# A change to a kernel

A Trainium2 kernel in raw Bass. Each change is traced through the code before it is run; then its result is given, and at the end why.

## The inputs

From the reference program:

~~~python
kernel_name = 'mk_conv_attn_hybrid_d2_conv_nchw256_r2_dcbaa4'
~~~

The reference program's inputs, by name, type and shape:

~~~text
x: float32 [4, 128, 32, 32]
L0_conv_Wq: float32 [16, 128]
L0_conv_bq: float32 [16]
L0_conv_Wk: float32 [16, 128]
L0_conv_bk: float32 [16]
L0_conv_Wv: float32 [128, 128]
L0_conv_bv: float32 [128]
L0_conv_gamma: float32 [1]
L1_attn_qkv_w: float32 [128, 2048]
L1_attn_qkv_b: float32 [2048]
L1_attn_lunchbox: float32 [128, 32]
L1_attn_proj_w: float32 [1024, 128]
L1_attn_proj_b: float32 [128]
L1_ffn_router_w: float32 [8, 128]
L1_ffn_w1: float32 [8, 341, 128]
L1_ffn_w2: float32 [8, 128, 341]
L1_ffn_w3: float32 [8, 341, 128]
~~~

## The kernel

This version passes the check below. Parts that the changes do not touch are left out, as marked.

~~~python
from contextlib import ExitStack
import concourse.bass as bass
from concourse import mybir
ALU = mybir.AluOpType
ACT = mybir.ActivationFunctionType
AX_X = mybir.AxisListType.X
F32 = mybir.dt.float32
F32R = mybir.dt.float32r
BF16 = mybir.dt.bfloat16
I32 = mybir.dt.int32
P = 128
C_IDENT = 0
# ... lines 13 to 15 left out
C_TILE = 145
# ... lines 17 to 22 left out
class Uses:
    def __init__(self, filled, drained, total, **first):
        self.filled, self.drained, self.total, self.first = filled, drained, total, first
    def before(self, i, use, n=0):
        return i * self.total + (self.first[use] + n + 1)
    def after(self, i, use, n=0):
        return i * self.total + (self.first[use] + n + 2)
    def full(self, i, use, n=0):
        return i * self.total + (self.first[use] + n + 1)
def conv_attn_moe_kernel(nc, x, cst, tri, tokid, pad_ids, wqk, bqk, wvT, bvB, gammaB, wq, bq, lunch, wvD, bvD, wp, bpB,
                         routerT, w13, w2T, out):
    IMAGES, C, N = x.shape
    TILES = N // P
    TOKENS = IMAGES * N
    DQK = 16
    STACK = 4 * DQK
    HEADS = wp.shape[1]
    EXPERTS = routerT.shape[1]
    HID2 = w13.shape[2]
    HID = HID2 // 2
    CHUNK = -(-HID // 3)
    REGION = TOKENS
    FFN_TILES = 2 * TOKENS // P + EXPERTS
# ... lines 46 to 50 left out
    assert GROUPS % 2 == 1
    AHEAD = 6
    H13 = 170
    W_A = HID2 // 2 + 1
# ... lines 55 to 60 stand in the diff
    with ExitStack() as ctx:
        def sb(name, shape, dt=F32):
            return ctx.enter_context(nc.sbuf_tensor(name + "_sb", shape, dt))
        def psum(name, shape):
            return ctx.enter_context(nc.psum_tensor(name, shape, F32))
        def sem(name):
            return ctx.enter_context(nc.semaphore(name))
# ... lines 68 to 70 left out
        wvT_s = sb("wvT_s", [P, C])
        vec_s = sb("vec_s", [P, 2])
        bvB_s = sb("bvB_s", [P, C])
        wq_s = sb("wq_s", [P, HEADS * P])
# ... lines 75 to 88 stand in the diff
        qk_sum = sb("qk_sum", [P, N])
        qk_hi = sb("qk_hi", [P, N], F32R)
        q_stack = sb("q_stack", [STACK + 2, N], F32R)
        k_stack = sb("k_stack", [STACK + 2, N], F32R)
        gbv = sb("gbv", [P, C])
        v_ext = sb("v_ext", [P, TILES, VCOLS])
        xt = sb("xt", [P, TILES, C])
# ... lines 96 to 101 left out
        t1 = sb("t1", [P, TILES, C])
        stats = sb("stats", [P, TILES, 6])
        mean_var = sb("mean_var", [P, TILES, 2])
        var_eps = sb("var_eps", [P, TILES])
        minus_half = sb("minus_half", [P, TILES])
        rstd = sb("rstd", [P, TILES])
        ln1 = sb("ln1", [P, TILES, C])
# ... lines 109 to 123 stand in the diff
        ln2 = sb("ln2", [P, TILES, C])
        small = sb("small", [P, 8, TILES])
        logit = sb("logit", [P, TILES, EXPERTS])
        prob = sb("prob", [P, TILES, EXPERTS])
# ... lines 128 to 132 left out
        both = sb("both", [P, TILES, EXPERTS], BF16)
# ... lines 134 to 176 left out
        y_out = [place_of[:, 4 * h:4 * h + 4, :].rearrange("p n c -> p (n c)") for place_of in (t1, ln1, ln2, xt) for h in range(2)]
        bank_a = [psum(f"bank_a{h}", [P, 512]) for h in range(2)]
        bank_s = [psum(f"bank_s{h}", [P, N]) for h in range(2)]
        bank_c = [psum(f"bank_c{h}", [P, 512]) for h in range(2)]
        loaded = {n: sem(f"{n}_loaded") for n in ("cst", "wqk", "wv", "attn", "router", "w2", "tok")}
        x_loaded, w13_loaded, w13_parts = sem("x_loaded"), sem("w13_loaded"), sem("w13_parts")
# ... lines 183 to 209 stand in the diff
        ids_ready, placed = sem("ids_ready"), sem("placed")
        slot_ready = sem("slot_ready")
        gathered = [sem(f"gathered{k}") for k in range(SLOTS8)]
        scattered = [sem(f"scattered{k}") for k in range(SLOTS8)]
        x_turned, x_hi_ready, x_lo_ready = sem("x_turned"), sem("x_hi_ready"), sem("x_lo_ready")
        h13_ready, silu_ready, hidden_ready = sem("h13_ready"), sem("silu_ready"), sem("hidden_ready")
# ... lines 216 to 222 stand in the diff
                for j in range(groups * SLOTS8):
                    tile(first + j, j % SLOTS8, j)
            begin(0, 1)
            body(0, 1)
            for g in range((GROUPS - 3) // 2):
                begin(g * 2 + 1, 2)
# ... lines 229 to 237 stand in the diff
        def gathered_value(t, k):
            return (t - k) * (16 // SLOTS8) + 16
        scattered_value = gathered_value
        ident = cst_s[:, C_IDENT:C_IDENT + P]
        block = ctx.enter_context(nc.Block())
        @block.sync
        def _(sp):
            sp.dma_start(xc[:], x[0]).then_inc(x_loaded, 16)
            sp.dma_start(wqk_s[:], wqk).then_inc(loaded["wqk"], 16)
            sp.dma_start(vec_s[:, 0:1], bqk).then_inc(loaded["wqk"], 16)
            sp.dma_start(vec_s[:, 1:2], gammaB).then_inc(loaded["wqk"], 16)
            sp.dma_start(cst_s[:], cst).then_inc(loaded["cst"], 16)
            sp.dma_start(tri_s[:], tri).then_inc(loaded["cst"], 16)
            sp.dma_start(wvT_s[:], wvT).then_inc(loaded["wv"], 16)
            sp.dma_start(bvB_s[:], bvB).then_inc(loaded["wv"], 16)
            for dst, src in ((wq_s, wq), (bq_s, bq), (lunch_s, lunch), (wvD_s, wvD), (bvD_s, bvD), (wp_raw, wp), (bpB_s, bpB)):
                sp.dma_start(dst if dst is wp_raw else dst[:], src).then_inc(loaded["attn"], 16)
# ... lines 255 to 279 left out
            for h in range(HALVES):
                for k in range(2):
                    rows = y_dram[k * TOKENS + h * HALF:k * TOKENS + (h + 1) * HALF, :]
# ... lines 283 to 288 left out
        def _(pe):
            def mm(bank, lhsT, rhs, start=True, stop=True):
                return nc.tensor.matmul(bank, lhsT, rhs, start=start, stop=stop)
# ... lines 292 to 324 left out
            def scores_by_key(i, m):
# ... lines 326 to 333 left out
                last.then_inc(s.filled, 1)
            def weigh_values(i, n):
                if n == 0:
                    for s in S:
                        pe.wait_ge(s.drained, s.after(i, "scores", TILES // 2 - 1))
                c = Cb[n % 2]
                pe.wait_ge(c.drained, c.before(i, "pv", n // 2))
# ... lines 341 to 343 left out
                last.then_inc(c.filled, 1)
            def turn_half(bank, src, h):
                for j in range(4):
                    last = nc.tensor.transpose(bank[:, j * C:(j + 1) * C], src[:, 4 * h + j, :], ident)
                return last
            def turn_ln1(i, h):
# ... lines 350 to 386 stand in the diff
                turn_half(bank_a[h], ln2, h).then_inc(A[h].filled, 1)
            def route(i, h):
                if h == 0:
                    pe.wait_ge(A[0].drained, A[0].before(*routed(A[0], i, "route")))
                pe.wait_ge(A[h].drained, A[h].after(*routed(A[h], i, "ln2")))
                for n in range(4 * h, 4 * h + 4):
                    last = mm(bank_a[0][:, n * EXPERTS:(n + 1) * EXPERTS], lnT[:, n * P:(n + 1) * P], routerT_s[:])
                if h == 1:
                    last.then_inc(A[0].filled, 1)
            def rank(i):
                pe.wait_ge(gate_step, i * GATE_STEPS + BOTH_STEP)
                pe.wait_ge(S[0].drained, S[0].before(*routed(S[0], i, "rank")))
                W = TILES * EXPERTS
                flat = both[:].rearrange("p n e -> p (n e)")
                mm(bank_s[0][:, 0:W], tri_s[:, 0:P], flat, stop=False)
                for n in range(1, TILES):
                    mm(bank_s[0][:, n * EXPERTS:W], tri_s[:, P:2 * P], flat[:, 0:W - n * EXPERTS], start=False, stop=False)
                for n in range(TILES):
# ... lines 405 to 412 stand in the diff
                for n in range(TILES):
# ... lines 414 to 419 stand in the diff
                    if not first and n == 4:
                        for h in range(2):
                            route(i - 1, h)
                if not last:
# ... lines 424 to 454 stand in the diff
            project_xt(0)
            pe.wait_ge(loaded["wv"], 32)
            project_v(0)
# ... lines 458 to 464 stand in the diff
            image(0, first=True)
            for i in range(1, IMAGES - 1):
                image(i)
            image(IMAGES - 1, last=True)
            for h in range(2):
                turn_ln2(IMAGES - 1, h)
                route(IMAGES - 1, h)
            rank(IMAGES - 1)
            def turn_x(t, k):
                at_least(pe, x_lo_ready, t - 1)
                pe.wait_ge(gathered[k], gathered_value(t, k))
                nc.tensor.transpose(bank_a[k % 2][:, 0:P], x_rows[k], ident).then_inc(x_turned, 1)
            def hidden13(t, k, e):
# ... lines 478 to 480 left out
                for h, cols in enumerate((slice(0, W_A), slice(W_A, HID2))):
                    dst = bank_s[k % 2][:, H13 + cols.start:H13 + cols.stop]
# ... lines 483 to 491 left out
            def result(t, k, e):
                pe.wait_ge(hiddenT_ready, t + 1)
                at_least(pe, y_kept, t)
                for c in range(3):
                    rows = min(CHUNK, HID - c * CHUNK)
# ... lines 497 to 540 left out
        def _(act):
            def stack_sums(i):
                for h in range(2):
                    act.wait_ge(A[h].filled, A[h].full(i, "qk"))
                    act.wait_ge(stack_step, i * STACK_STEPS + 1)
                    nc.scalar.activation(qk_sum[:, h * HALF:(h + 1) * HALF], bank_a[h][:, :], ACT.Identity,
                                         bias=vec_s[:, 0:1]).then_inc(A[h].drained, 1)
            def keep_xt(i):
                for h in range(2):
                    if not isinstance(i, int) or i > 0:
                        act.wait_ge(Cb[h].drained, Cb[h].after(i - 1, "pv", K - 1))
                    act.wait_ge(A[h].filled, A[h].full(i, "xt"))
                    nc.scalar.copy(xt[:, 4 * h:4 * h + 4, :], bank_a[h][:, :].rearrange("p (n c) -> p n c", c=C)).then_inc(A[h].drained, 1)
            def max_rows(i):
                for h in range(2):
                    act.wait_ge(A[h].filled, A[h].full(i, "rows"))
                    nc.scalar.copy(q_stack[STACK:STACK + 2, h * HALF:(h + 1) * HALF],
                                   bank_a[h][STACK:STACK + 2, :]).then_inc(A[h].drained, 1)
            def exps(i, m):
                s = S[m % 2]
                act.wait_ge(s.filled, s.full(i, "scores", m // 2))
                nc.scalar.activation(probs[:, m, :], bank_s[m % 2][:, :], ACT.Exp, scale=DQK ** -0.5).then_inc(s.drained, 1)
            def split_w13(part):
                act.wait_ge(w13_loaded, 16)
# ... lines 565 to 580 stand in the diff
            def gate_exps(i):
                act.wait_ge(gate_step, i * GATE_STEPS + SECOND_STEP)
                nc.scalar.activation(prob[:].rearrange("p n e -> p (n e)"), logit[:].rearrange("p n e -> p (n e)"), ACT.Exp)
                nc.scalar.activation(second[:], lesser[:], ACT.Exp).then_inc(exp_ready, 1)
            def image(i, first=False, last=False):
                if not first:
                    for h in range(2):
                        keep_ln2T(i - 1, h)
                    gate_exps(i - 1)
                if not last:
# ... lines 591 to 603 stand in the diff
            image(0, first=True)
            for i in range(1, IMAGES - 1):
                image(i)
            image(IMAGES - 1, last=True)
            keep_ln2T(IMAGES - 1, 0)
            split_w13(slice(0, 4 * HID2))
# ... lines 610 to 612 left out
            def silu(t, k):
                act.wait_ge(h13_ready, t + 1)
                at_least(act, hidden_ready, t - 1)
                nc.scalar.activation(silu1[k % 2], bank_s[k % 2][:, H13:H13 + HID], ACT.Silu).then_inc(silu_ready, 1)
# ... lines 617 to 642 left out
        def _(dve):
            V = nc.vector
            def step(ins, s, start, n):
                ins.then_inc(s, 1)
                dve.wait_ge(s, start + n)
            def bcast_e(ap):
                return ap.unsqueeze(2).broadcast_to([P, TILES, EXPERTS])
            def make_stacks(i):
                s0 = i * STACK_STEPS + 1
# ... lines 652 to 654 left out
                for k, (dst, lo) in enumerate(((q_stack, 0), (k_stack, STACK))):
                    rows = slice(lo, lo + STACK)
# ... lines 657 to 664 left out
            def row_max(i, n):
                for h in range(2):
                    dve.wait_ge(A[h].filled, A[h].full(i, "scores", n))
                    V.reduce_max(row_max2[:, n, h:h + 1], bank_a[h][:, :], AX_X).then_inc(A[h].drained, 1)
            def negate_max(i):
                s0 = i * MAX_STEPS
                for h in range(2):
                    dve.wait_ge(A[h].drained, A[h].after(i, "scores", TILES - 1))
                step(V.tensor_reduce(neg_max[:], row_max2[:], AX_X, ALU.max, negate=True), max_step, s0, 1)
                step(V.tensor_copy(neg_max_hi[:], neg_max[:]), max_step, s0, 2)
                V.tensor_copy(max_cols[:, :, STACK], neg_max_hi[:].bitcast(F32)).then_inc(max_step, 1)
                V.tensor_tensor(max_cols[:, :, STACK + 1], neg_max[:], neg_max_hi[:].bitcast(F32), ALU.subtract).then_inc(max_step, 1)
            def attended(i, n):
                c = Cb[n % 2]
                dve.wait_ge(c.filled, c.full(i, "pv", n // 2))
                s0 = (i * TILES) + n
                V.reciprocal(rden[:, n:n + 1], bank_c[n % 2][:, C:VCOLS]).then_inc(den_ready, 1)
                dve.wait_ge(den_ready, s0 + 1)
# ... lines 683 to 689 stand in the diff
                V.tensor_scalar(var_eps[:, tiles], mean_var[:, tiles, 1], eps, None, ALU.add).then_inc(norm_step, 1)
            def normalise(i, src, dst, tiles, which):
                dve.wait_ge(rstd_ready, i * 4 + (which + 1))
                for n in range(tiles.start, tiles.stop):
                    last = V.tensor_scalar(dst[:, n, :], src(n), mean_var[:, n, 0:1], rstd[:, n:n + 1], ALU.subtract, ALU.mult)
                last.then_inc(norm_step, 1)
            def t1_stats(i, n):
                c = Cb[n % 2]
                dve.wait_ge(c.drained, c.after(i, "pv", n // 2))
                last = V.bn_stats(stats[:, n, :], t1[:, n, :])
# ... lines 700 to 740 stand in the diff
            def gate_chain(i, from_step):
                done = [from_step]
                def at(ins):
                    done[0] += 1
                    step(ins, gate_step, i * GATE_STEPS, done[0])
                return at
            def shift_logits(i):
                at = gate_chain(i, 0)
                psl = bank_a[0][:, 0:TILES * EXPERTS].rearrange("p (n e) -> p n e", e=EXPERTS)
                dve.wait_ge(A[0].filled, A[0].full(*routed(A[0], i, "route")))
                at(V.tensor_reduce(mx, psl, AX_X, ALU.max))
                V.tensor_tensor(logit[:], psl, bcast_e(mx), ALU.subtract).then_inc(A[0].drained, 1)
                dve.wait_ge(A[0].drained, A[0].after(*routed(A[0], i, "route")))
# ... lines 754 to 779 left out
            def keep_ranks(i):
                at = gate_chain(i, BOTH_STEP)
                W = TILES * EXPERTS
                dve.wait_ge(exp_ready, i + 1)
                dve.wait_ge(S[0].filled, S[0].full(*routed(S[0], i, "rank")))
                at(V.tensor_tensor(logit[:], bank_s[0][:, 0:W].rearrange("p (n e) -> p n e", e=EXPERTS),
                                   base[:].unsqueeze(1).broadcast_to([P, TILES, EXPERTS]), ALU.add))
                V.tensor_tensor(base[:], bank_s[0][:, W:W + EXPERTS], base[:], ALU.add).then_inc(S[0].drained, 1)
            def set_slots(i):
# ... lines 789 to 791 left out
                at(V.tensor_reduce(slot_f, pick[:].rearrange("p k n e -> p (k n) e"), AX_X, ALU.add))
                dve.wait_ge(tok_step, i + 1)
                at(V.tensor_copy(slots[:], slot_f))
            def image(i, first=False, last=False):
                half_a, half_b, t1_tile = slice(0, 4), slice(4, 8), lambda n: t1[:, n, :]
                for n in range(TILES):
# ... lines 798 to 803 stand in the diff
                        norm_vars(i, half_a, 0, 1e-5)
                    if n == 5:
                        if not first:
                            shift_logits(i - 1)
                        normalise(i, t1_tile, ln1, half_a, 0)
                    if n == 6 and not first:
                        pick_first(i - 1)
                t1_stats(i, TILES - 1)
                norm_vars(i, half_b, 4, 1e-5)
                if not first:
                    pick_second(i - 1)
                normalise(i, t1_tile, ln1, half_b, 1)
                if not last:
# ... lines 817 to 837 stand in the diff
            for bank in (*A, *S, *Cb):
                dve.sem_inc(bank.drained, 1)
            for s, by in ((stack_step, 1), (tok_step, 1), (ln2_stored, 16)):
                dve.sem_inc(s, by)
            dve.wait_ge(loaded["wqk"], 48)
            dve.wait_ge(loaded["cst"], 32)
            dve.wait_ge(loaded["wv"], 32)
            V.tensor_scalar(gbv[:], bvB_s[:], vec_s[:, 1:2], None, ALU.mult).then_inc(consts_made, 1)
# ... lines 846 to 851 left out
            dve.wait_ge(loaded["attn"], 16 * 7)
            V.tensor_scalar(nbq[:], bq_s[:], float(N), None, ALU.mult).then_inc(heads_made, 1)
            V.tensor_reduce(lunch_sum[:], lunch_s[:], AX_X, ALU.add).then_inc(setup, 1)
            V.tensor_copy(base[:], cst_s[:, C_BASE:C_BASE + EXPERTS]).then_inc(setup, 1)
            dve.wait_ge(setup, 2)
            V.tensor_scalar(lunch_sum[:], lunch_sum[:], float(max(P, lunch.shape[1])) ** -0.5, None, ALU.mult).then_inc(heads_made, 1)
            V.tensor_reduce(wp_sum[:], wp_raw.rearrange("p k c -> p c k"), AX_X, ALU.add).then_inc(heads_made, 1)
# ... lines 859 to 868 stand in the diff
            pick_first(IMAGES - 1)
            pick_second(IMAGES - 1)
            def ready_token(t, k):
                V.tensor_scalar(tok_slot[:, k:k + 1], ids[:, bass.ds(t, 1)], TOKENS - 1, None, ALU.bitwise_and).then_inc(slot_ready, 1)
# ... lines 873 to 882 left out
            dve.wait_ge(S[0].filled, S[0].full(*routed(S[0], IMAGES - 1, "rank")))
# ... lines 884 to 893 left out
            expert, before, row = (tile_at[:, k:k + 1] for k in range(3))
# ... lines 895 to 934 left out
            tiles = cst_s[0:1, C_TILE:C_TILE + FFN_TILES]
# ... lines 936 to 975 left out
            def add_first(h):
# ... lines 977 to 981 left out
                last.then_inc(y_added, 1)
            def keep_out(h):
                dve.wait_ge(y_turned, h + 1)
                V.tensor_copy(y_out[h], bank_a[h % 2][:, :]).then_inc(out_kept, 1)
# ... lines 986 to 990 left out
        @block.gpsimd
        def _(pool):
            G = nc.gpsimd
# ... lines 994 to 1008 stand in the diff
            pool.wait_ge(loaded["attn"], 16 * 7)
            pool.wait_ge(loaded["tok"], 16)
# ... lines 1011 to 1022 stand in the diff
                    rstds(i, which)
            image(0, first=True)
            for i in range(1, IMAGES):
                image(i)
            for k, part in enumerate((slice(0, 4 * HID2), slice(4 * HID2, W13))):
                pool.wait_ge(w13_parts, k + 1)
                G.tensor_tensor(w13_lo[:, part], w13_raw[:, part], w13_hi[:, part].bitcast(F32), ALU.subtract).then_inc(w13_low, 1)
# ... lines 1030 to 1039 stand in the diff
                    gather(t + AHEAD, (k + AHEAD) % SLOTS8)
                scatter(t, k)
            pool.wait_ge(ids_stored, 16 * 2 * TILES * (IMAGES - 1))
            pool.wait_ge(ln2_stored, 16 * IMAGES + 16)
            pool.wait_ge(rows_ready, 1)
            G.indirect_dma_start(ids_rows[:], None, ids_dram.rearrange("(a b) c -> a (b c)", b=P),
                                 bass.IndirectOffsetOnAxis(ap=tile_row[0:FFN_TILES, :], axis=0)).then_inc(ids_loaded, 16)
# ... lines 1047 to 1050 left out
def host_layout(np, ml, d):
# ... lines 1052 to 1054 left out
    tiles = n // P
# ... lines 1056 to 1060 left out
    ident = np.eye(P, dtype=np.float32)
# ... lines 1062 to 1072 left out
    rows = np.arange(P)
# ... lines 1074 to 1114 left out
~~~

## The check

Each version is built for the chip and then run in the instruction-level simulator with its race detector on. The run must end, and the outputs must be finite and agree with the reference within bounds. A version can fail by a data race, a semaphore race, a deadlock, NaN or inf, wrong values, a read of memory that it has not written, or a refusal by the build. The simulator fills memory that was never written with NaN and refuses most reads of bytes that still belong to an earlier tile.

## Change 1, to the kernel above

~~~diff
--- before.py
+++ after.py
@@ -55,6 +55,8 @@
     SLOTS = pad_ids.shape[0] * pad_ids.shape[1]
     HALF = N // 2
     VCOLS = C + 1
+    RING = 4
+    PAIRS = HEADS // 2
     ids_dram = nc.dram_tensor("ids_dram", [SLOTS, 1], I32, kind="Internal").ap()
     ln2_dram = nc.dram_tensor("ln2_dram", [TOKENS, C], F32, kind="Internal").ap()
     y_dram = nc.dram_tensor("y_dram", [RESULTS, C], F32, kind="Internal").ap()
@@ -75,14 +77,16 @@
         bq_s = sb("bq_s", [P, HEADS])
         lunch_s = sb("lunch_s", [P, lunch.shape[1]])
         wvD_s = sb("wvD_s", [P, HEADS, C])
+        wv_hi = sb("wv_hi", [P, HEADS * C], F32R)
+        wv_lo = sb("wv_lo", [P, HEADS * C], F32R)
         bvD_s = sb("bvD_s", [P, HEADS])
         wp_hi = sb("wp_hi", [P, HEADS, C], F32R)
         wp_lo = sb("wp_lo", [P, HEADS, C], F32R)
         bpB_s = sb("bpB_s", [P, C])
         routerT_s = sb("routerT_s", [P, EXPERTS])
-        weights = sb("weights", [P, 2 * HEADS * HEADS * C])
-        weff_hi, weff_lo = (weights[:, k * HEADS * HEADS * C:(k + 1) * HEADS * HEADS * C].bitcast(F32R)
-                            .rearrange("p (k h c) -> p k h c", h=HEADS, c=C) for k in range(2))
+        weights = sb("weights", [P, 2 * EXPERTS * HID2])
+        vh_hi, vh_lo = (weights[:, k * RING * N:(k + 1) * RING * N].bitcast(F32R)
+                        .rearrange("p (h n) -> p h n", n=N) for k in range(2))
         W13 = EXPERTS * HID2
         w13_hi, w13_lo = (weights[:, k * W13:(k + 1) * W13].bitcast(F32R) for k in range(2))
         xc = sb("xc", [P, N])
@@ -109,15 +113,17 @@
         lnT = sb("lnT", [P, N])
         lnT_hi = sb("lnT_hi", [P, N], F32R)
         lnT_lo = sb("lnT_lo", [P, N], F32R)
+        outT = lnT
+        def by_stride(half, h):
+            return half[:].rearrange("c (k p) -> c p k", k=HEADS)[:, h * (P // 2):(h + 1) * (P // 2), :]
         ln1_sum = sb("ln1_sum", [P, 2])
         nbq = sb("nbq", [P, HEADS])
         lunch_sum = sb("lunch_sum", [P, 1])
         qsum = sb("qsum", [P, HEADS])
         g_head = sb("g_head", [P, HEADS])
-        g_wv = qk_hi[:].bitcast(F32).rearrange("p (h c) -> p h c", c=C)
-        g_wv_hi = sb("g_wv_hi", [P, HEADS, C], F32R)
-        g_wv_lo = sb("g_wv_lo", [P, HEADS, C], F32R)
         g_bv = sb("g_bv", [P, HEADS])
+        bp_col = sb("bp_col", [P, 1])
+        out_bias = sb("out_bias", [P, HEADS])
         wp_sum = sb("wp_sum", [P, C])
         t2 = sb("t2", [P, IMAGES * TILES, C])
         wp_raw = t2[:, (IMAGES - 1) * TILES:IMAGES * TILES, :]
@@ -183,27 +189,28 @@
         ids_cleared = sem("ids_cleared")
         consts_made, pool_made = sem("consts_made"), sem("pool_made")
         K = TILES // 2
-        A = [Uses(sem("a_filled0"), sem("a_drained0"), 6 + TILES, qk=0, xt=1, v=2, scores=3, rows=3 + TILES, ln2=4 + TILES, route=5 + TILES),
-             Uses(sem("a_filled1"), sem("a_drained1"), 5 + TILES, qk=0, xt=1, v=2, scores=3, rows=3 + TILES, ln2=4 + TILES)]
-        S = [Uses(sem("s_filled0"), sem("s_drained0"), K + 1 + HEADS // 2, scores=0, rank=K, weff=K + 1),
-             Uses(sem("s_filled1"), sem("s_drained1"), K + HEADS // 2, scores=0, weff=K)]
+        A = [Uses(sem("a_filled0"), sem("a_drained0"), 7 + TILES, qk=0, xt=1, v=2, scores=3, rows=3 + TILES, turned=4 + TILES, ln2=5 + TILES, route=6 + TILES),
+             Uses(sem("a_filled1"), sem("a_drained1"), 6 + TILES, qk=0, xt=1, v=2, scores=3, rows=3 + TILES, turned=4 + TILES, ln2=5 + TILES)]
+        S = [Uses(sem("s_filled0"), sem("s_drained0"), K + 1 + HEADS // 2, scores=0, rank=K, vh=K + 1),
+             Uses(sem("s_filled1"), sem("s_drained1"), K + HEADS // 2, scores=0, vh=K)]
         Cb = [Uses(sem("c_filled0"), sem("c_drained0"), K + 3, pv=0, ln1=K, qsum=K + 1, attn=K + 2),
-              Uses(sem("c_filled1"), sem("c_drained1"), K + 2, pv=0, ln1=K, attn=K + 1)]
+              Uses(sem("c_filled1"), sem("c_drained1"), K + 3, pv=0, ln1=K, bias=K + 1, attn=K + 2)]
         def routed(bank, i, use):
             past = isinstance(i, int) and i == IMAGES - 1
-            first = bank.first["ln2" if "ln2" in bank.first else "rank"]
+            first = bank.first["turned" if "turned" in bank.first else "rank"]
             return i + 1, use, -first if past else 0
         stack_step, max_step = sem("stack_step"), sem("max_step")
         norm_step, gate_step = sem("norm_step"), sem("gate_step")
         rstd_ready, exp_ready = sem("rstd_ready"), sem("exp_ready")
         ln2_stored, ids_stored = sem("ln2_stored"), sem("ids_stored")
-        STACK_STEPS, MAX_STEPS, NORM_STEPS, GATE_STEPS = 3, 4, 24, 23
+        STACK_STEPS, MAX_STEPS, NORM_STEPS, GATE_STEPS = 3, 4, 16, 23
         LN1_STEP, SECOND_STEP, BOTH_STEP, SLOT_STEP = 8, 6, 11, 15
-        LN2_STEP = (20, 24)
-        G_STEP = (13, 16)
-        setup, den_ready, tok_step, bias_added = sem("setup"), sem("den_ready"), sem("tok_step"), sem("bias_added")
-        heads_made, weff_high, lnT_split = sem("heads_made"), sem("weff_high"), sem("lnT_split")
-        MAX_BESIDE = [[0], [1], [2], [3], [4], [5], [6], [7]]
+        LN2_STEP = (12, 16)
+        setup, den_ready, tok_step = sem("setup"), sem("den_ready"), sem("tok_step")
+        heads_made, vh_high, lnT_high, lnT_low, sums_ready = sem("heads_made"), sem("vh_high"), sem("lnT_high"), sem("lnT_low"), sem("sums_ready")
+        wv_turned, wv_high, g_step, bias_ready = sem("wv_turned"), sem("wv_high"), sem("g_step"), sem("bias_ready")
+        G_STEPS = 3
+        MAX_BESIDE = [[], [], [0], [1], [2], [3], [4, 5], [6, 7]]
         table_ready, table_step = sem("table_ready"), sem("table_step")
         rows_ready, ids_loaded, ids_exact, ids_turned = sem("rows_ready"), sem("ids_loaded"), sem("ids_exact"), sem("ids_turned")
         w13_low = sem("w13_low")
@@ -216,7 +223,7 @@
         hidden_turned, hiddenT_ready = sem("hidden_turned"), sem("hiddenT_ready")
         y_ready, y_kept = sem("y_ready"), sem("y_kept")
         y_loaded = [sem(f"y_loaded{h}") for h in range(HALVES)]
-        y_added, y_scaled, y_turned, waits_passed = sem("y_added"), sem("y_scaled"), sem("y_turned"), sem("waits_passed")
+        y_added, y_scaled, y_turned = sem("y_added"), sem("y_scaled"), sem("y_turned")
         out_kept, out_stored = sem("out_kept"), sem("out_stored")
         def experts_loop(eng, tile, begin=lambda group, groups: None):
             def body(first, groups):
@@ -229,9 +236,6 @@
                 body(g * (2 * SLOTS8) + SLOTS8, 2)
             begin(GROUPS - 2, 2)
             body((GROUPS - 2) * SLOTS8, 2)
-        def wait_apart(eng, s, value):
-            eng.wait_ge(s, value)
-            eng.sem_inc(waits_passed, 1)
         def at_least(eng, s, value):
             if not isinstance(value, int) or value > 0:
                 eng.wait_ge(s, value)
@@ -350,37 +354,56 @@
                 pe.wait_ge(norm_step, i * NORM_STEPS + LN1_STEP // 2 * (h + 1))
                 pe.wait_ge(Cb[h].drained, Cb[h].before(i, "ln1"))
                 turn_half(bank_c[h], ln1, h).then_inc(Cb[h].filled, 1)
+            def turn_wv():
+                pe.wait_ge(loaded["attn"], 16 * 7)
+                for h in range(2):
+                    for j in range(4):
+                        last = nc.tensor.transpose(bank_c[h][:, j * C:(j + 1) * C], wvD_s[:, 4 * h + j, :], ident)
+                    last.then_inc(wv_turned, 1)
+                nc.tensor.transpose(bank_s[0][:, 0:P], bpB_s[:], ident).then_inc(wv_turned, 1)
             def head_sums(i):
-                for h in range(2):
-                    pe.wait_ge(Cb[h].drained, Cb[h].after(i, "ln1"))
+                pe.wait_ge(sums_ready, 2 * i + 2)
+                pe.wait_ge(Cb[0].drained, Cb[0].after(i, "ln1"))
                 for hd in range(HEADS):
                     last = mm(bank_c[0][:, 2 * hd:2 * hd + 2], wq_s[:, hd * P:(hd + 1) * P], ln1_sum[:, :])
                 last.then_inc(Cb[0].filled, 1)
-            def head_weight(i, hd):
-                pe.wait_ge(norm_step, i * NORM_STEPS + G_STEP[hd // 4])
+            def head_values(i, hd):
                 s = S[hd % 2]
-                pe.wait_ge(s.drained, s.before(i, "weff", hd // 2))
-                for h in range(2):
-                    for n, (g, w) in enumerate(((g_wv_hi, wp_hi), (g_wv_hi, wp_lo), (g_wv_lo, wp_hi))):
-                        last = mm(bank_s[hd % 2][:, h * HALF:(h + 1) * HALF], g[:, hd, :],
-                                  w[:, 4 * h:4 * h + 4, :].rearrange("p k c -> p (k c)"), start=(n == 0), stop=(n == 2))
+                pe.wait_ge(s.drained, s.before(i, "vh", hd // 2))
+                if hd == 0:
+                    pe.wait_ge(lnT_high, 2 * i + 2)
+                for n, (w, t) in enumerate(((wv_hi, lnT_hi), (wv_lo, lnT_hi), (wv_hi, lnT_lo))):
+                    if hd == 0 and n == 2:
+                        pe.wait_ge(lnT_low, 2 * i + 2)
+                    for h in range(2):
+                        last = mm(bank_s[hd % 2][:, h * HALF:(h + 1) * HALF], w[:, hd * C:(hd + 1) * C], t[:, h * HALF:(h + 1) * HALF],
+                                  start=(n == 0), stop=(n == 2))
                 last.then_inc(s.filled, 1)
             def biases(i):
-                for h in range(2):
-                    pe.wait_ge(Cb[h].drained, Cb[h].before(i, "attn"))
-                    for hd in range(4):
-                        mm(bank_c[h][:, hd * C:(hd + 1) * C], g_bv[:, 4 * h + hd:4 * h + hd + 1].broadcast_to([P, P]),
-                           wp_sum[:], start=(hd == 0), stop=False)
-            def linear_attention(i, h, k):
-                if k == 0:
-                    pe.wait_ge(lnT_split, 2 * i + 2)
+                pe.wait_ge(g_step, i * G_STEPS + G_STEPS)
+                pe.wait_ge(Cb[1].drained, Cb[1].before(i, "bias"))
+                mm(bank_c[1][:, 0:HEADS], wp_sum[:], g_bv[:]).then_inc(Cb[1].filled, 1)
+            def project_heads(i, pair, ks):
+                h, r = pair // 2, pair % 2
+                if ks.start == 0:
                     for s in S:
-                        pe.wait_ge(s.drained, s.after(i, "weff", 2 * h + 1))
-                for n, (t, w) in enumerate(((lnT_hi, weff_hi), (lnT_hi, weff_lo), (lnT_lo, weff_hi))):
-                    last = mm(bank_c[h][:, :], t[:, k:N:HEADS], w[:, k, 4 * h:4 * h + 4, :].rearrange("p h c -> p (h c)"),
-                              start=False, stop=(k == HEADS - 1 and n == 2))
-                if k == HEADS - 1:
+                        pe.wait_ge(s.drained, s.after(i, "vh", pair))
+                    if r == 0:
+                        pe.wait_ge(Cb[h].drained, Cb[h].before(i, "attn"))
+                dst = bank_c[h][:, r * 2 * P:(r + 1) * 2 * P]
+                for k in ks:
+                    for n, (w, v) in enumerate(((wp_hi, vh_hi), (wp_lo, vh_hi), (wp_hi, vh_lo))):
+                        last = mm(dst, w[:, k, :], v[:, 2 * r:2 * r + 2, k * P:(k + 1) * P],
+                                  start=(k == 0 and n == 0), stop=(k == HEADS - 1 and n == 2))
+                if r == 1 and ks.stop == HEADS:
                     last.then_inc(Cb[h].filled, 1)
+            def turn_out(i, h):
+                pe.wait_ge(Cb[h].drained, Cb[h].after(i, "attn"))
+                pe.wait_ge(A[h].drained, A[h].before(*routed(A[h], i, "turned")))
+                for j in range(4):
+                    n = 4 * h + j
+                    last = nc.tensor.transpose(bank_a[h][:, j * C:(j + 1) * C], outT[:, n * P:(n + 1) * P], ident)
+                last.then_inc(A[h].filled, 1)
             def turn_ln2(i, h):
                 pe.wait_ge(norm_step, i * NORM_STEPS + LN2_STEP[h])
                 pe.wait_ge(A[h].drained, A[h].before(*routed(A[h], i, "ln2")))
@@ -405,8 +428,8 @@
                     last = mm(bank_s[0][:, W:W + EXPERTS], tri_s[:, P:2 * P], both[:, n, :], start=False, stop=(n == TILES - 1))
                 last.then_inc(S[0].filled, 1)
             def pass_routing():
-                for bank, uses in ((A[0], 2), (A[1], 1), (S[0], 1)):
-                    pe.wait_ge(bank.drained, bank.before(0, "rank" if bank is S[0] else "ln2"))
+                for bank, uses in ((A[0], 3), (A[1], 2), (S[0], 1)):
+                    pe.wait_ge(bank.drained, bank.before(0, "rank" if bank is S[0] else "turned"))
                     pe.sem_inc(bank.filled, uses)
                     pe.sem_inc(bank.drained, uses)
             def image(i, first=False, last=False):
@@ -414,6 +437,8 @@
                     weigh_values(i, n)
                     if first and n == 0:
                         pass_routing()
+                    if not first and n == 0:
+                        turn_out(i - 1, 1)
                     if not first and n == 3:
                         for h in range(2):
                             turn_ln2(i - 1, h)
@@ -424,31 +449,36 @@
                     project_qk(i + 1)
                     project_xt(i + 1)
                 if first:
-                    pe.wait_ge(loaded["attn"], 16 * 7)
-                    pe.wait_ge(heads_made, 5)
+                    pe.wait_ge(heads_made, 8)
                 turn_ln1(i, 0)
                 if not first:
                     rank(i - 1)
                 turn_ln1(i, 1)
-                head_sums(i)
                 if not last:
                     project_v(i + 1)
-                for hd in range(HEADS):
-                    head_weight(i, hd)
+                head_values(i, 0)
+                head_sums(i)
+                head_values(i, 1)
+                for hd in range(2, HEADS):
                     if not last:
                         for n in MAX_BESIDE[hd]:
                             scores_by_query(i + 1, n)
+                    head_values(i, hd)
+                    if hd == 2:
+                        biases(i)
                     if hd == 3:
-                        biases(i)
-                    if hd >= 4:
-                        for k in (2 * (hd - 4), 2 * (hd - 4) + 1):
-                            linear_attention(i, 0, k)
+                        project_heads(i, 0, range(HEADS))
+                    if hd == 5:
+                        project_heads(i, 1, range(HEADS))
                 if not last:
                     max_rows(i + 1)
+                turn_out(i, 0)
                 for k in range(HEADS):
-                    linear_attention(i, 1, k)
+                    project_heads(i, 2 + k // 4, range(k % 4 * 2, k % 4 * 2 + 2))
                     if not last:
                         scores_by_key(i + 1, k)
+                if last:
+                    turn_out(i, 1)
             pe.wait_ge(loaded["wqk"], 48)
             project_qk(0)
             pe.wait_ge(loaded["cst"], 32)
@@ -458,7 +488,9 @@
             pe.wait_ge(consts_made, 4)
             for n in range(TILES):
                 scores_by_query(0, n)
+            turn_wv()
             max_rows(0)
+            pe.wait_ge(wv_high, 3)
             for m in range(TILES):
                 scores_by_key(0, m)
             pe.wait_ge(loaded["router"], 16)
@@ -565,16 +597,25 @@
                 for c in Cb:
                     act.wait_ge(c.filled, c.full(IMAGES - 1, "attn"))
                 nc.scalar.copy(w13_hi[:, part], w13_raw[:, part]).then_inc(w13_parts, 1)
+            def keep_wv():
+                for h in range(2):
+                    act.wait_ge(wv_turned, h + 1)
+                    nc.scalar.copy(wv_hi[:, h * HALF:(h + 1) * HALF], bank_c[h][:, :]).then_inc(wv_high, 1)
+                act.wait_ge(wv_turned, 3)
+                nc.scalar.copy(bp_col[:], bank_s[0][:, 0:1]).then_inc(wv_high, 1)
             def keep_ln1T(i):
                 for h in range(2):
                     act.wait_ge(Cb[h].filled, Cb[h].full(i, "ln1"))
+                    nc.scalar.copy(by_stride(lnT_hi, h), bank_c[h][:, :].rearrange("c (p k) -> c p k", k=HEADS)).then_inc(lnT_high, 1)
+                for h in range(2):
                     nc.scalar.activation(lnT[:, h * HALF:(h + 1) * HALF], bank_c[h][:, :], ACT.Identity,
-                                         accum_out=ln1_sum[:, h:h + 1]).then_inc(Cb[h].drained, 1)
-            def keep_weff(i):
+                                         accum_out=ln1_sum[:, h:h + 1]).then_inc(sums_ready, 1)
+            def keep_head_values(i):
+                act.wait_ge(g_step, i * G_STEPS + 2)
                 for hd in range(HEADS):
                     s = S[hd % 2]
-                    act.wait_ge(s.filled, s.full(i, "weff", hd // 2))
-                    nc.scalar.copy(weff_hi[:, :, hd, :], bank_s[hd % 2][:, :].rearrange("p (k c) -> p k c", c=C)).then_inc(weff_high, 1)
+                    act.wait_ge(s.filled, s.full(i, "vh", hd // 2))
+                    nc.scalar.activation(vh_hi[:, hd % RING, :], bank_s[hd % 2][:, :], ACT.Copy, scale=g_head[:, hd:hd + 1]).then_inc(vh_high, 1)
             def keep_ln2T(i, h):
                 act.wait_ge(A[h].filled, A[h].full(*routed(A[h], i, "ln2")))
                 nc.scalar.copy(lnT[:, h * HALF:(h + 1) * HALF], bank_a[h][:, :]).then_inc(A[h].drained, 1)
@@ -591,13 +632,14 @@
                     stack_sums(i + 1)
                     keep_xt(i + 1)
                 keep_ln1T(i)
-                keep_weff(i)
+                keep_head_values(i)
                 if not last:
                     max_rows(i + 1)
                     for m in range(TILES):
                         exps(i + 1, m)
             stack_sums(0)
             keep_xt(0)
+            keep_wv()
             max_rows(0)
             for m in range(TILES):
                 exps(0, m)
@@ -683,7 +725,7 @@
                 V.scalar_tensor_tensor(out=t1[:, n, :], in0=bank_c[n % 2][:, 0:C], scalar=rden[:, n:n + 1],
                                        in1=xt[:, n, :], op0=ALU.mult, op1=ALU.add).then_inc(c.drained, 1)
             def norm_vars(i, tiles, first, eps):
-                wait_apart(dve, norm_step, i * NORM_STEPS + (first + 1))
+                dve.wait_ge(norm_step, i * NORM_STEPS + (first + 1))
                 for n in range(tiles.start, tiles.stop):
                     last = V.bn_aggr(mean_var[:, n, :], stats[:, n, :])
                 step(last, norm_step, i * NORM_STEPS, first + 2)
@@ -700,41 +742,47 @@
                 if n % 4 == 3:
                     last.then_inc(norm_step, 1)
             def head_weights(i):
-                s0 = i * NORM_STEPS
+                s0 = i * G_STEPS
                 dve.wait_ge(Cb[0].filled, Cb[0].full(i, "qsum"))
                 V.tensor_reduce(qsum[:], bank_c[0][:, 0:2 * HEADS].rearrange("p (h t) -> p h t", t=2), AX_X, ALU.add).then_inc(Cb[0].drained, 1)
                 dve.wait_ge(Cb[0].drained, Cb[0].after(i, "qsum"))
-                step(V.tensor_tensor(qsum[:], qsum[:], nbq[:], ALU.add), norm_step, s0, 9)
-                step(V.tensor_scalar(g_head[:], qsum[:], lunch_sum[:, 0:1], None, ALU.mult), norm_step, s0, 10)
-                V.tensor_tensor(g_bv[:], g_head[:], bvD_s[:], ALU.mult)
-                for half in range(2):
-                    hs = slice(4 * half, 4 * half + 4)
-                    step(V.tensor_tensor(g_wv[:, hs], wvD_s[:, hs], g_head[:, hs].unsqueeze(2).broadcast_to([P, 4, C]), ALU.mult),
-                         norm_step, s0, 11 + 3 * half)
-                    step(V.tensor_copy(g_wv_hi[:, hs], g_wv[:, hs]), norm_step, s0, 12 + 3 * half)
-                    V.tensor_tensor(g_wv_lo[:, hs], g_wv[:, hs], g_wv_hi[:, hs].bitcast(F32), ALU.subtract).then_inc(norm_step, 1)
-            def low_weff(i, hd):
+                step(V.tensor_tensor(qsum[:], qsum[:], nbq[:], ALU.add), g_step, s0, 1)
+                step(V.tensor_scalar(g_head[:], qsum[:], lunch_sum[:, 0:1], None, ALU.mult), g_step, s0, 2)
+                V.tensor_tensor(g_bv[:], g_head[:], bvD_s[:], ALU.mult).then_inc(g_step, 1)
+            def low_lnT(i):
+                for h in range(2):
+                    dve.wait_ge(lnT_high, 2 * i + h + 1)
+                    V.tensor_tensor(by_stride(lnT_lo, h), bank_c[h][:, :].rearrange("c (p k) -> c p k", k=HEADS),
+                                    by_stride(lnT_hi, h).bitcast(F32), ALU.subtract).then_inc(Cb[h].drained, 1)
+                dve.sem_inc(lnT_low, 2)
+            def low_head_values(i, hd):
                 s = S[hd % 2]
-                dve.wait_ge(weff_high, i * HEADS + (hd + 1))
-                V.tensor_tensor(weff_lo[:, :, hd, :], bank_s[hd % 2][:, :].rearrange("p (k c) -> p k c", c=C),
-                                weff_hi[:, :, hd, :].bitcast(F32), ALU.subtract).then_inc(s.drained, 1)
-            def linear_attended(i):
-                dve.wait_ge(bias_added, i + 1)
-                for h in range(2):
-                    dve.wait_ge(Cb[h].filled, Cb[h].full(i, "attn"))
-                    V.tensor_tensor(t2[:, bass.ds(i * TILES + 4 * h, 4), :], bank_c[h][:, :].rearrange("p (n c) -> p n c", c=C),
-                                    t1[:, 4 * h:4 * h + 4, :], ALU.add).then_inc(Cb[h].drained, 1)
-                    wait_apart(dve, Cb[h].drained, Cb[h].after(i, "attn"))
-                    for n in range(4 * h, 4 * h + 4):
-                        last = V.bn_stats(stats[:, n, :], t2[:, bass.ds(i * TILES + n, 1), :])
-                    last.then_inc(norm_step, 1)
-                    norm_vars(i, slice(4 * h, 4 * h + 4), 16 + 4 * h, 1e-5)
-                    if h == 0:
-                        norm2(i, 0)
+                dve.wait_ge(vh_high, i * HEADS + (hd + 1))
+                V.scalar_tensor_tensor(out=vh_lo[:, hd % RING, :], in0=bank_s[hd % 2][:, :], scalar=g_head[:, hd:hd + 1],
+                                       in1=vh_hi[:, hd % RING, :].bitcast(F32), op0=ALU.mult, op1=ALU.subtract).then_inc(s.drained, 1)
+            def keep_bias(i):
+                dve.wait_ge(Cb[1].filled, Cb[1].full(i, "bias"))
+                V.tensor_scalar(out_bias[:], bank_c[1][:, 0:HEADS], bp_col[:, 0:1], None, ALU.add).then_inc(Cb[1].drained, 1)
+            def keep_outT(i, h):
+                if h == 0:
+                    dve.wait_ge(Cb[1].drained, Cb[1].after(i, "bias"))
+                dve.wait_ge(Cb[h].filled, Cb[h].full(i, "attn"))
+                V.tensor_tensor(outT[:, h * HALF:(h + 1) * HALF].rearrange("c (n p) -> c n p", p=P), bank_c[h][:, :].rearrange("c (n p) -> c n p", p=P),
+                                out_bias[:, 4 * h:4 * h + 4].unsqueeze(2).broadcast_to([P, 4, P]), ALU.add).then_inc(Cb[h].drained, 1)
+            def linear_attended(i, h):
+                use = routed(A[h], i, "turned")
+                dve.wait_ge(A[h].filled, A[h].full(*use))
+                V.tensor_tensor(t2[:, i * TILES + 4 * h:i * TILES + 4 * h + 4, :], bank_a[h][:, :].rearrange("p (n c) -> p n c", c=C),
+                                t1[:, 4 * h:4 * h + 4, :], ALU.add).then_inc(A[h].drained, 1)
+                dve.wait_ge(A[h].drained, A[h].after(*use))
+                for n in range(4 * h, 4 * h + 4):
+                    last = V.bn_stats(stats[:, n, :], t2[:, i * TILES + n, :])
+                last.then_inc(norm_step, 1)
+                norm_vars(i, slice(4 * h, 4 * h + 4), 8 + 4 * h, 1e-5)
             def norm2(i, h):
                 if h == 0:
-                    wait_apart(dve, ln2_stored, 16 * i + 16)
-                normalise(i, lambda n: t2[:, bass.ds(i * TILES + n, 1), :], ln2, slice(4 * h, 4 * h + 4), 2 + h)
+                    dve.wait_ge(ln2_stored, 16 * i + 16)
+                normalise(i, lambda n: t2[:, i * TILES + n, :], ln2, slice(4 * h, 4 * h + 4), 2 + h)
             mx, z, wmax, den = (small[:, k, :] for k in range(4))
             rev = cst_s[:, C_RANK:C_RANK + EXPERTS].unsqueeze(1).broadcast_to([P, TILES, EXPERTS])
             flat = "p n e -> p (n e)"
@@ -798,6 +846,8 @@
                     attended(i, n)
                     if n >= 1:
                         t1_stats(i, n - 1)
+                    if n == 0 and not first:
+                        linear_attended(i - 1, 1)
                     if n == 1 and not first:
                         norm2(i - 1, 1)
                     if n == 4:
@@ -817,21 +867,29 @@
                     make_stacks(i + 1)
                 if not first:
                     keep_ranks(i - 1)
-                head_weights(i)
+                low_lnT(i)
                 if not last:
                     keep_v(i + 1)
-                for hd in range(HEADS):
+                head_weights(i)
+                low_head_values(i, 0)
+                low_head_values(i, 1)
+                for hd in range(2, HEADS):
                     if not last:
                         for n in MAX_BESIDE[hd]:
                             row_max(i + 1, n)
-                        if MAX_BESIDE[hd] and MAX_BESIDE[hd][-1] == TILES - 1:
-                            negate_max(i + 1)
-                    low_weff(i, hd)
-                    if hd == 1 and not first:
+                    if hd == 3:
+                        keep_bias(i)
+                    low_head_values(i, hd)
+                    if hd == 3 and not first:
                         set_slots(i - 1)
-                linear_attended(i)
+                if not last:
+                    negate_max(i + 1)
+                keep_outT(i, 0)
+                linear_attended(i, 0)
+                norm2(i, 0)
                 if not first and not last:
                     set_gates(i - 1)
+                keep_outT(i, 1)
             V.memset(max_cols[:], 0.0).then_inc(consts_made, 1)
             V.memset(v_ext[:, :, C:VCOLS], 1.0).then_inc(consts_made, 1)
             V.memset(k_stack[STACK:STACK + 2, :].bitcast(F32), 1.0).then_inc(consts_made, 1)
@@ -859,10 +917,15 @@
             V.tensor_copy(wp_hi[:], wp_raw).then_inc(heads_made, 1)
             dve.wait_ge(heads_made, 4)
             V.tensor_tensor(wp_lo[:], wp_raw, wp_hi[:].bitcast(F32), ALU.subtract).then_inc(heads_made, 1)
+            dve.wait_ge(wv_high, 3)
+            for h in range(2):
+                V.tensor_tensor(wv_lo[:, h * HALF:(h + 1) * HALF], bank_c[h][:, :], wv_hi[:, h * HALF:(h + 1) * HALF].bitcast(F32), ALU.subtract).then_inc(heads_made, 1)
+            dve.sem_inc(heads_made, 1)
             image(0, first=True)
             for i in range(1, IMAGES - 1):
                 image(i)
             image(IMAGES - 1, last=True)
+            linear_attended(IMAGES - 1, 1)
             norm2(IMAGES - 1, 1)
             set_gates(IMAGES - 2)
             shift_logits(IMAGES - 1)
@@ -994,15 +1057,15 @@
             G.memset(minus_half[:], -0.5).then_inc(pool_made, 1)
             pool.wait_ge(pool_made, 1)
             def rstds(i, which):
-                tiles, step_ready = slice(4 * (which % 2), 4 * (which % 2) + 4), (3, 7, 19, 23)[which]
+                tiles, step_ready = slice(4 * (which % 2), 4 * (which % 2) + 4), (3, 7, 11, 15)[which]
                 pool.wait_ge(norm_step, i * NORM_STEPS + step_ready)
                 G.tensor_tensor(rstd[:, tiles], var_eps[:, tiles], minus_half[:, tiles], ALU.pow).then_inc(rstd_ready, 1)
             def scatter_ids(i):
-                wait_apart(pool, gate_step, i * GATE_STEPS + SLOT_STEP)
+                pool.wait_ge(gate_step, i * GATE_STEPS + SLOT_STEP)
                 for k in range(2 * TILES):
                     G.indirect_dma_start(ids_dram, bass.IndirectOffsetOnAxis(ap=slots[:, k:k + 1], axis=0),
                                          tok[:, k:k + 1], None).then_inc(ids_stored, 16)
-                wait_apart(pool, ids_stored, 16 * 2 * TILES * (i + 1))
+                pool.wait_ge(ids_stored, 16 * 2 * TILES * (i + 1))
                 G.tensor_scalar(tok[:], tok[:], float(N), None, ALU.add).then_inc(tok_step, 1)
                 pool.wait_ge(tok_step, i + 2)
             pool.wait_ge(ids_cleared, 16)
@@ -1011,12 +1074,6 @@
             def image(i, first=False):
                 for which in range(2):
                     rstds(i, which)
-                for h in range(2):
-                    wait_apart(pool, Cb[h].drained, Cb[h].after(i, "ln1"))
-                G.tensor_copy(lnT_hi[:], lnT[:]).then_inc(lnT_split, 1)
-                pool.wait_ge(lnT_split, 2 * i + 1)
-                G.tensor_tensor(lnT_lo[:], lnT[:], lnT_hi[:].bitcast(F32), ALU.subtract).then_inc(lnT_split, 1)
-                G.tensor_tensor(t1[:], t1[:], bpB_s[:].unsqueeze(1).broadcast_to([P, TILES, C]), ALU.add).then_inc(bias_added, 1)
                 if not first:
                     scatter_ids(i - 1)
                 for which in range(2, 4):
@@ -1030,10 +1087,10 @@
             def gather(t, k):
                 if not isinstance(t, int) or t >= SLOTS8:
                     pool.wait_ge(x_turned, t - (SLOTS8 - 1))
-                wait_apart(pool, slot_ready, t + 1)
+                pool.wait_ge(slot_ready, t + 1)
                 G.indirect_dma_start(x_rows[k], None, ln2_dram, bass.IndirectOffsetOnAxis(ap=tok_slot[:, k:k + 1], axis=0)).then_inc(gathered[k], 16)
             def scatter(t, k):
-                wait_apart(pool, y_kept, t + 1)
+                pool.wait_ge(y_kept, t + 1)
                 G.indirect_dma_start(y_dram, bass.IndirectOffsetOnAxis(ap=id_slot[:, k:k + 1], axis=0), y_rows[k], None).then_inc(scattered[k], 16)
             def tile(t, k, j):
                 if not isinstance(t, int) or t + AHEAD < FFN_TILES:
~~~

### Trace

1. Hunks in order.
 - Constants: `RING = 4`, `PAIRS`.
 - SBUF: `wv_hi`, `wv_lo` added; `weights` resized; `vh_hi`, `vh_lo` are rings of 4 heads by N; `outT = lnT`; `by_stride`; `g_wv*` removed; `bp_col`, `out_bias` added.
 - Counters: A gains `turned`; S `weff` becomes `vh`; Cb[1] gains `bias`; NORM_STEPS is 16; new semaphores `vh_high`, `lnT_high`, `lnT_low`, `sums_ready`, `wv_turned`, `wv_high`, `g_step`, `bias_ready`.
 - `wait_apart` and `waits_passed` removed.
 - PE: `turn_wv`, `head_values`, `biases`, `project_heads`, `turn_out`, new order in `image`.
 - ACT: `keep_wv`, `keep_ln1T`, `keep_head_values`.
 - DVE: `low_lnT`, `low_head_values`, `keep_bias`, `keep_outT`, `linear_attended`, the prologue `wv_lo`.
 - Pool: the lnT split and the `t1` bias add removed, step numbers changed.

2. Space. `g_wv_hi/lo` gave 2·8·128·4 = 8192 bytes per partition, and `wv_hi/lo` take 8192. `out_bias` and `bp_col` add tens of bytes. `weights` depends on EXPERTS·HID2; with 8 experts and HID2 = 2·341 = 682 from the input shapes it takes 2·8·682·4 = 43648 bytes per partition, against 2·8·8·128·4 = 65536 before.

3. Algebra. The old weight was the sum over d of g[d]·wvD[d,hd,c]·wp[d,k,c']. The new path turns wvD to [c, d], multiplies by lnT, and scales row d by `g_head[:, hd:hd+1]`. `by_stride` sends token 8p+k to column 128k+p, and half h covers p from 64h to 64h+63; `bank_c[h]` viewed `c (p k)` gives the same 64 by 8 shape. `project_heads` reads columns k·128 onward with `wp[:, k, :]`, so head 4h+2r+j lands in columns 256r+128j, matching `outT`. The bias is `wp_sum`.T times `g_bv` plus a column of the turned `bpB_s`. The values agree.

4. Does the ring of 4 overwrite live heads? Pair 0 reads slots 0 and 1 after hd=3 and before `head_values(i, 4)`. ACT writes slot 0 for hd=4 only after S[0] is filled by those later matmuls, and PE matmuls complete in order. Pair 1 reads slots 2 and 3 after hd=5, before hd=6. Pairs 2 and 3 read heads 4..7. The wait `s.after(i, "vh", pair)` covers heads 2·pair and 2·pair+1, whose drained increment comes from the `vh_lo` write, itself behind `vh_high`. Closed.

5. Two groups in one bank: pair 0 uses columns 0:256 of `bank_c[0]` and pair 1 uses 256:512. Pair 1's `start` clears bits only, after pair 0 has stopped. Closed.

6. Counters. Norm steps are 1..8 for ln1, then 9,10,11,12 and 13..16 for ln2; rstds wait for 3, 7, 11, 15. `pass_routing` skips turned, ln2, route: 3 on A[0], 2 on A[1], 1 on S[0]. Cb[1] is pv K, ln1, bias, attn = K+3. `heads_made`: nbq, lunch, wp_sum, wp_hi, wp_lo = 5, two `wv_lo` and a `sem_inc` = 8. These agree.

7. Deadlock, middle image. `head_values(i,0)` needs `lnT_low` from `low_lnT`, which needs ACT's `lnT_high`. Then `head_sums` runs, DVE gives `g_step` 2, ACT drains heads 0 and 1, and PE reaches hd=2. `biases` needs `g_step` 3, already issued; DVE takes it at hd=3 in `keep_bias`. `turn_out(i,0)` needs `keep_outT(i,0)`, which follows pair 1. `turn_out(i-1,1)` follows `weigh_values(i,0)`, and DVE takes it after `attended(i,0)`. No cycle appears.

8. `turn_wv` in the prologue. It writes `bank_c[0]`, `bank_c[1]` and `bank_s[0]`. ACT copies them into `wv_hi` and `bp_col` and counts `wv_high` to 3. PE waits for `wv_high` 3 before `scores_by_key(0, m)`, so `bank_s[0]` is safe. But `bank_c` has a second reader: DVE's `V.tensor_tensor(wv_lo[...], bank_c[h][:, :], ...)`, after `dve.wait_ge(wv_high, 3)`. What holds the next PE write to `bank_c[0]` until this read is done?

9. That next write is `weigh_values(0, 0)`. Its printed waits are S drained to 0+0+3+2 = 5, counted by ACT's `exps`, and `c.before(0, "pv", 0)` = 1. The value 1 comes from `dve.sem_inc(bank.drained, 1)`, issued far ahead of the `wv_lo` lines. The `wv_lo` reads increment only `heads_made`. PE waits for `heads_made` 8 only under `if first:` after the whole pv loop, by which time `bank_c` has been written. The scores depend on `negate_max(0)`; every printed place between the `attn` wait and `image(0)` lacks it, so it precedes the `wv_lo` reads and gives no order either. Nothing printed orders the DVE read before the PE write; in time the DVE reads may well come first, but that is not an order.

10. `low_lnT`. Each `tensor_tensor` writing `lnT_lo` increments `Cb[h].drained`; then comes a bare `dve.sem_inc(lnT_low, 2)`. PE waits only for `lnT_low` 2i+2 before reading `lnT_lo` in `head_values(i, 0)`, n=2. Does the bare increment mean the writes are done? The Trainium skill's PSUM page says a sequencer-only semaphore operation waits for dispatch of earlier instructions and is no completion signal. No wait on `Cb[h].drained` stands between the writes and the `sem_inc`. PE's own wait on `Cb[0].drained` comes in `head_sums`, after `head_values(i, 0)`, and `Cb[1].drained` only in `biases`. So `lnT_lo` can be read while it is written, in every image.

11. `keep_ln1T` and `low_lnT` on one bank. ACT increments `lnT_high` after the `lnT_hi` copy of half 0, later reads `bank_c[0]` again for `accum_out`, counting `sums_ready`. DVE reads `bank_c[0]` on `lnT_high` 2i+1, with no wait on `sums_ready`. ACT and DVE reads of one bank are then unordered. The PSUM page counts read against read as a bank collision. Overwriting is covered: `head_sums` waits for both `sums_ready` and `drained`.

12. `outT` shares `lnT`. ACT's ln1 activation into `lnT` precedes `sums_ready`, then `head_sums`, then DVE's qsum, then `keep_outT`. `keep_ln2T` writes after PE's later ln2 turns, behind `turn_out` on the same queue. `route` reads precede the next `turn_ln1`. Closed.

13. `w13_hi` over `weights`: `split_w13` waits for Cb `attn` filled of the last image, after all `project_heads`. Closed. Dropping `wait_apart` leaves the same `wait_ge`, and `waits_passed` has no printed waiter.

14. Weighing. Arithmetic, ring and counters hold. Three unordered pairs remain, all data races: first in program order the prologue `bank_c` read against `weigh_values(0, 0)`, then the shared bank read, then `lnT_lo` behind a bare `sem_inc`. The last rests directly on the rule for sequencer increments and recurs in every image. The forecast is a data race reported by the detector.

Verdict before the run: it fails with a data race (chance of passing: 10 in 100).

### Result

The version failed with a data race.

~~~text
PsumBankConflict: PSUM bank conflict (core 0): PE WRITE(bank_c0) and the earlier DVE READ(bank_c0) both use PSUM bank 6, partitions 0-31, and nothing orders them: the earlier instruction is DVE instruction #37 and engine PE is only synchronized with DVE instructions through #29.
Prior Instruction I-7284 : DVE TensorTensor wait:S[wv_high]>=3 out=[dt.float32r@wv_lo_sb_set:[[1024, 128], [1, 512]]] in=[dt.float32@bank_c0_set:[[512, 128], [1, 512]], dt.float32@wv_hi_sb_set:[[1024, 128], [1, 512]]] op=AluOpType.subtract  update:S[heads_made]++1
Current Instruction I-250 :  PE Matmult wait:S[c_drained0]>=1 out=[dt.float32@bank_c0_set:[[512, 128], [1, 129]]] in=[dt.float32@v_ext_sb_set:[[1032, 128], [1, 129]], dt.float32@probs_sb_set:[[8192, 128], [1, 128]]] start_tensor_calc=True stop_tensor_calc=False tile_size=(128, 128) tile_position=(0, 0) 
~~~

## Trying a fix

Step 9 found this fault. DVE instruction #37 is the `wv_lo` read of `bank_c0`, which updates `heads_made`; PE's I-250 is the 129-column matmul of `weigh_values(0, 0)`, whose own wait is `c_drained0` >= 1. The patch also mends steps 10 and 11.

~~~diff
--- before.py
+++ after.py
@@ -208,5 +208,5 @@
         LN2_STEP = (12, 16)
         setup, den_ready, tok_step = sem("setup"), sem("den_ready"), sem("tok_step")
-        heads_made, vh_high, lnT_high, lnT_low, sums_ready = sem("heads_made"), sem("vh_high"), sem("lnT_high"), sem("lnT_low"), sem("sums_ready")
+        heads_made, vh_high, lnT_high, sums_ready = sem("heads_made"), sem("vh_high"), sem("lnT_high"), sem("sums_ready")
         wv_turned, wv_high, g_step, bias_ready = sem("wv_turned"), sem("wv_high"), sem("g_step"), sem("bias_ready")
         G_STEPS = 3
@@ -375,5 +375,6 @@
                 for n, (w, t) in enumerate(((wv_hi, lnT_hi), (wv_lo, lnT_hi), (wv_hi, lnT_lo))):
                     if hd == 0 and n == 2:
-                        pe.wait_ge(lnT_low, 2 * i + 2)
+                        for c in Cb:
+                            pe.wait_ge(c.drained, c.after(i, "ln1"))
                     for h in range(2):
                         last = mm(bank_s[hd % 2][:, h * HALF:(h + 1) * HALF], w[:, hd * C:(hd + 1) * C], t[:, h * HALF:(h + 1) * HALF],
@@ -449,6 +450,4 @@
                     project_qk(i + 1)
                     project_xt(i + 1)
-                if first:
-                    pe.wait_ge(heads_made, 8)
                 turn_ln1(i, 0)
                 if not first:
@@ -494,4 +493,5 @@
             for m in range(TILES):
                 scores_by_key(0, m)
+            pe.wait_ge(heads_made, 8)
             pe.wait_ge(loaded["router"], 16)
             image(0, first=True)
@@ -753,7 +753,7 @@
                 for h in range(2):
                     dve.wait_ge(lnT_high, 2 * i + h + 1)
+                    dve.wait_ge(sums_ready, 2 * i + h + 1)
                     V.tensor_tensor(by_stride(lnT_lo, h), bank_c[h][:, :].rearrange("c (p k) -> c p k", k=HEADS),
                                     by_stride(lnT_hi, h).bitcast(F32), ALU.subtract).then_inc(Cb[h].drained, 1)
-                dve.sem_inc(lnT_low, 2)
             def low_head_values(i, hd):
                 s = S[hd % 2]
~~~

`heads_made` reaches 8 only after both `wv_lo` reads, now before the first `weigh_values`. PE takes `lnT_lo` on the completion counts of its writers, and DVE reads `bank_c` after ACT's sums. No total changes, and each new wait has a producer that does not need the waiter. The risk is a further fault in later images or the expert part, which the first run never reached. Chance of passing: 77 in 100.

The patched version passed the check.

The run confirms that the patched version passes, on the simulator and not on a chip. The patch cures the reported race. The mends for steps 10 and 11 went in the same run, so neither is proven alone. Given up: image 0's value weighing can no longer overlap the `wv_lo` split, nor `low_lnT` on half 0 ACT's copy of half 1. The bare `dve.sem_inc(heads_made, 1)` stays; it is harmless, but the wait for 8 counts it, so it could go only if that wait were lowered to 7.

## Why change 1 failed

A PSUM bank borrowed outside its `Uses` counters is protected only where the next use is ordered, directly or through other waits, after the completion of each borrowed access. Before the change `bank_c` had no such use in the printed prologue, and the initial drained count truly meant a free bank.

A chip is exposed too: the Trainium skill's PSUM page says a TensorE write and a VectorE read on one bank and quadrant at once raise `PSUM_COLLISION`, and the reader mostly gets wrong data. Whether the two overlap in time there was not run.

The trace in hindsight. The forecast before the first run was right, and steps 8 and 9 decided it.

Step 6 counted `heads_made` as 8 correctly. The eighth is a bare `sem_inc`, but a wait for all eight still needs the seven that ride on instructions, so it is not the fault that step 10 finds in `lnT_low`, where every count is bare.

Step 7 says that ACT drains heads 0 and 1; ACT only counts `vh_high`, and the `drained` increments ride on DVE's `low_head_values`, as step 4 says. The order that step 7 finds is not changed by this.

Step 9's placing of `negate_max(0)` rests on left-out lines.

The faults of steps 10 and 11 were not reported in the failing run. The patched version has neither: PE waits for the `drained` counts that ride on the `lnT_lo` writes, and DVE waits for `sums_ready` before it reads a bank that ACT also reads.

To carry over. When a prologue borrows PSUM banks outside their use counters, check that the first counted use is ordered, by its own wait or through others, after the last borrowed access on every engine; a drained count granted in advance does not cover it.
